# A change to a kernel

A Trainium2 kernel in Tile. Each change is traced through the code before it is run; then its result is given, and at the end why.

## The inputs

From the reference program:

~~~python
kernel_name = 'mk_hybrid_d1_jaxref_r8_484a71'
~~~

The reference program's inputs, by name, type and shape:

~~~text
L0_attn_a_x: float32 [4, 256, 512]
L0_attn_a_w_attn: float32 [1536, 512]
L0_attn_a_w_proj: float32 [512, 512]
L0_attn_a_adapter_wte: float32 [10, 512]
L0_attn_a_gating: float32 [1]
L0_attn_b_in_proj_w: float32 [18560, 512]
L0_attn_b_conv_w: float32 [10240, 1, 4]
L0_attn_b_conv_b: float32 [10240]
L0_attn_b_dt_bias: float32 [128]
L0_attn_b_A_log: float32 [128]
L0_attn_b_D: float32 [128]
L0_attn_b_norm_w: float32 [8192]
L0_attn_b_out_w: float32 [512, 8192]
L0_ffn_weight: float32 [512, 512]
L0_ffn_bias: float32 [512]
L0_ffn_centroids: float32 [64, 512]
L0_ffn_assignments: int32 [512]
~~~

## The kernel

This version passes the check below. Parts that the changes do not touch are left out, as marked.

~~~python
from contextlib import ExitStack
import numpy as np
import concourse.bass as bass
import concourse.tile as tile
from concourse import mybir
# ... lines 6 to 11 stand in the diff
AX = mybir.AxisListType
PSUM = bass.MemoryType.PSUM
DRAM = bass.MemoryType.DRAM
P = 128
B, L, C = 4, 256, 512
NT = B * L
TT = NT // P
KC = C // P
NH, HD = 32, 16
NA = 10
H, PD, N, G = 128, 64, 128, 8
INTER = H * PD
NB = INTER // P
GB = NB // G
NCL = 64
EPS = 1e-5
# ... lines 28 to 35 stand in the diff
NCOL = _at
NCOL_KEEP = COLS["tri"][1]
def constants():
    c = np.zeros((P, NCOL), np.float32)
    def put(name, v):
        c[: v.shape[0], COLS[name][0] : COLS[name][1]] = v
    r = np.arange(P)
    put("ident", np.eye(P, dtype=np.float32))
# ... lines 44 to 62 stand in the diff
@with_exitstack
def hybrid_kernel(
    ctx: ExitStack,
    tc: tile.TileContext,
    x_in, cst, wq, wk, wv, wte, wproj, gating,
    win, wdt, wout, nw, cw, cb, dskip, dtb, alog,
    ffw, ffb, cent, asg, out,
):
    nc = tc.nc
    load = nc.sync.dma_start
    keep = ctx.enter_context(tc.tile_pool(name="keep", bufs=1))
    dram = ctx.enter_context(tc.tile_pool(name="dram", bufs=1, space=DRAM))
    x = keep.tile([P, TT, C], F32, name="x")
    con = keep.tile([P, NCOL_KEEP], F32, name="con")
    xv = x_in.rearrange("(t p) c -> p t c", p=P)
    for t in range(TT):
        load(x[:, t, :], xv[:, t, :])
    load(con, cst[:, :NCOL_KEEP])
    ident = con[:, : COLS["ident"][1]]
    tri = con[:, COLS["tri"][0] : COLS["tri"][1]]
    eps = keep.tile([P, 1], F32, name="eps")
    nc.vector.memset(eps, EPS)
    ones = keep.tile([P, P], F32, name="ones")
    nc.vector.memset(ones, 1.0)
    def split(hl, v):
        nc.scalar.copy(hl[0], v)
        nc.vector.tensor_tensor(hl[1], v, hl[0].bitcast(F32), ALU.subtract)
    def mm3(o, ls, rs):
        n = len(ls)
        for k in range(n):
            (lh, ll), (rh, rl) = ls[k], rs[k]
            nc.tensor.matmul(o, lh, rh, start=(k == 0), stop=False)
            nc.tensor.matmul(o, lh, rl, start=False, stop=False)
            nc.tensor.matmul(o, ll, rh, start=False, stop=(k == n - 1))
    def layernorm(ps, xs):
        es = ExitStack()
        ln = es.enter_context(tc.tile_pool(name="ln", bufs=2))
        mv = ln.tile([P, TT, 2], F32, name="mv")
        rstd = ln.tile([P, TT], F32, name="rstd")
        for half in range(2):
            ts = range(half * 4, half * 4 + 4)
            hs = slice(half * 4, half * 4 + 4)
            for t in ts:
                st = ln.tile([P, 6], F32, name="st")
                nc.vector.bn_stats(st, x[:, t, :])
                nc.vector.bn_aggr(mv[:, t, :], st)
            nc.scalar.activation(rstd[:, hs], mv[:, hs, 1], AF.Sqrt, bias=eps)
            nc.vector.reciprocal(rstd[:, hs], rstd[:, hs])
            for t in ts:
                xn = ln.tile([P, C], F32, name="xn")
                nc.vector.tensor_scalar(
                    xn, x[:, t, :], mv[:, t, 0:1], rstd[:, t : t + 1], ALU.subtract, ALU.mult
                )
                tr = ps.tile([P, KC, P], F32, name="tr", tag="m")
                for k in range(KC):
                    nc.tensor.transpose(tr[:, k, :], xn[:, k * P : (k + 1) * P], ident)
                ts_ = slice(t * P, (t + 1) * P)
                if len(xs) == 1:
                    nc.scalar.copy(xs[0][:, :, ts_], tr)
                else:
                    split([v[:, :, ts_] for v in xs], tr)
        es.close()
    def attention():
# ... lines 126 to 132 stand in the diff
            ps_s = pool("a_s", 3, space=PSUM)
            ps_t = pool("a_t", 2, space=PSUM)
            ps_y = pool("a_y", 1, space=PSUM)
# ... lines 136 to 368 stand in the diff
            w1 = pool("f1", 1)
            p2 = pool("f2", 2)
            ps = pool("f_m", 3, space=PSUM)
            ps_l = pool("f_l", 2, space=PSUM)
            ps_c = pool("f_c", 1, space=PSUM)
            ffb_s = w1.tile([P, C], F32, name="ffb_s")
            load(ffb_s, ffb.to_broadcast([P, C]))
            idx_s = w1.tile([NCL, 1], F32, name="idx_s")
            load(idx_s, cst[:NCL, COLS["idx"][0] : COLS["idx"][1]])
            asg_i = w1.tile([NCL, C], I32, name="asg_i")
            load(asg_i, asg.to_broadcast([NCL, C]))
            onehot = w1.tile([NCL, C], F32, name="onehot")
            nc.vector.tensor_copy(onehot, asg_i)
            nc.vector.tensor_scalar(onehot, onehot, idx_s, None, ALU.is_equal)
            xs = [w1.tile([P, KC, NT], F32R, name=f"fx{i}") for i in range(2)]
            raw = w1.tile([P, KC, C], F32, name="ffw_r")
            load(raw, ffw)
            fw = [w1.tile([P, KC, C], F32R, name=f"ffw{i}") for i in range(2)]
            split(fw, raw)
            rawc = w1.tile([P, KC, NCL], F32, name="cent_r")
            load(rawc, cent)
            ce = [w1.tile([P, KC, NCL], F32R, name=f"cent{i}") for i in range(2)]
            split(ce, rawc)
            layernorm(ps, xs)
            hits = w1.tile([P, TT, NCL], F32, name="hits")
            qsel = w1.tile([P, TT], F32, name="qsel")
            dense = w1.tile([P, TT, C], F32, name="dense")
            cnt = ps_c.tile([NCL, P], F32, name="cnt", tag="cnt")
            for t in range(TT):
                rows = slice(t * P, (t + 1) * P)
                pl = ps_l.tile([P, NCL], F32, name="pl", tag="pl")
                mm3(pl, [[v[:, k, rows] for v in xs] for k in range(KC)],
                    [[v[:, k, :] for v in ce] for k in range(KC)])
                pd = ps.tile([P, C], F32, name="pd", tag="m")
                mm3(pd, [[v[:, k, rows] for v in xs] for k in range(KC)],
                    [[v[:, k, :] for v in fw] for k in range(KC)])
                nm = p2.tile([P, 1], F32, name="fnm")
                nc.vector.tensor_reduce(nm, pl, AX.X, ALU.max, negate=True)
                nc.vector.tensor_scalar(nm, nm, 10.0, None, ALU.mult)
                e = p2.tile([P, NCL], F32, name="fe")
                se = p2.tile([P, 1], F32, name="fse")
                nc.scalar.activation(e, pl, AF.Exp, bias=nm, scale=10.0, accum_out=se)
                nc.vector.reciprocal(se, se)
                nc.vector.tensor_scalar(hits[:, t, :], e, se, 0.01, ALU.mult, ALU.is_gt)
                nc.vector.tensor_reduce(qsel[:, t : t + 1], hits[:, t, :], AX.X, ALU.max)
                nc.vector.tensor_tensor(dense[:, t, :], pd, ffb_s, ALU.add)
            for t in range(TT):
                nc.tensor.matmul(
                    cnt, hits[:, t, :], ones, start=(t == 0), stop=(t == TT - 1)
                )
            csel = w1.tile([NCL, P], F32, name="csel")
            nc.vector.tensor_scalar(csel, cnt, 0.5, None, ALU.is_gt)
            pr = ps.tile([P, C], F32, name="pr", tag="m")
            nc.tensor.matmul(pr, csel, onehot, start=True, stop=True)
            rsel = w1.tile([P, C], F32, name="rsel")
            nc.vector.tensor_copy(rsel, pr)
            ov = out.rearrange("(t p) c -> p t c", p=P)
            for t in range(TT):
                nc.vector.scalar_tensor_tensor(
                    dense[:, t, :], dense[:, t, :], qsel[:, t : t + 1], rsel, ALU.mult, ALU.mult
                )
                if final:
                    nc.vector.tensor_tensor(dense[:, t, :], x[:, t, :], dense[:, t, :], ALU.add)
                    load(ov[:, t, :], dense[:, t, :])
                else:
                    nc.gpsimd.tensor_tensor(x[:, t, :], x[:, t, :], dense[:, t, :], ALU.add)
    def mixer():
        with ExitStack() as es:
            pool = lambda name, bufs, **kw: es.enter_context(tc.tile_pool(name=name, bufs=bufs, **kw))
            w1 = pool("m1", 1)
            pw = pool("mw", 3)
            ps = pool("m_m", 2, space=PSUM)
            ps_p = pool("m_p", 2, space=PSUM)
            ps_y = pool("m_y", 1, space=PSUM)
            NW = win.shape[0]
            raws, pieces = {}, {}
            xs = [w1.tile([P, KC, NT], F32R, name=f"mx{i}") for i in range(2)]
            def fetch(i):
                if i < NW and i not in raws:
                    raws[i] = pw.tile([P, KC, P], F32, name="wr", tag="wr", bufs=3)
                    load(raws[i], win[i])
            def prepare(i):
                for n in range(i, i + 3):
                    fetch(n)
                if i < NW and i not in pieces:
                    pieces[i] = [pw.tile([P, KC, P], F32R, name=f"w{j}", tag=f"w{j}") for j in range(2)]
                    split(pieces[i], raws.pop(i))
            def project(w):
                pp = ps_p.tile([P, NT], F32, name="pp", tag="pp")
                for half in range(2):
                    cols = slice(half * 512, half * 512 + 512)
                    mm3(pp[:, cols], [[v[:, k, :] for v in w] for k in range(KC)],
                        [[v[:, k, cols] for v in xs] for k in range(KC)])
# ... lines 462 to 481 left out
            with tc.tile_pool(name="dt", bufs=1) as dp:
# ... lines 483 to 510 left out
                first = cum.rearrange("p (b c i) -> p b c i", b=B, c=2)[:, :, 0, :]
# ... lines 512 to 514 left out
                for half in range(2):
                    for src, d in ((cum, 0), (dt, 1)):
                        tr = ps.tile([P, 4, P], F32, name="trd", tag="m")
# ... lines 518 to 527 left out
                tr = ps.tile([P, 4, P], F32, name="trd", tag="m")
# ... lines 529 to 531 left out
            p2 = pool("m2", 2)
            def conv(pp, ch, tag, bufs):
# ... lines 534 to 537 left out
                av = acc.rearrange("p (b t) -> p b t", b=B)
                pv = pp.rearrange("p (b t) -> p b t", b=B)
# ... lines 540 to 547 left out
            def scores(bt, ct):
                gm = p2.tile([P, B, 3, P], F32, name="gm", tag="gm")
                for b in range(B):
                    pg = ps.tile([P, 3, P], F32, name="pg", tag="m")
                    k0, k1 = bt[:, b * L : b * L + P], bt[:, b * L + P : (b + 1) * L]
                    q0, q1 = ct[:, b * L : b * L + P], ct[:, b * L + P : (b + 1) * L]
                    nc.tensor.matmul(pg[:, 0, :], k0, q0, start=True, stop=True)
                    nc.tensor.matmul(pg[:, 2, :], k0, q1, start=True, stop=True)
                    nc.tensor.matmul(pg[:, 1, :], k1, q1, start=True, stop=True)
                    nc.vector.tensor_tensor(gm[:, b], pg, tri.rearrange("p (s i) -> p s i", s=3), ALU.mult)
                return gm
            def rows(h):
# ... lines 560 to 579 left out
            def turned(n, x2):
                xd = p2.tile([P, TT, P], F32, name="xd", tag="xd", bufs=1)
                for half in range(2):
                    hs = slice(half * 4, half * 4 + 4)
                    tr = ps.tile([P, 4, P], F32, name="trx", tag="m")
                    for q in range(4):
                        c = half * 4 + q
                        nc.tensor.transpose(tr[:, q, :], x2[:, c * P : (c + 1) * P], ident)
                    nc.scalar.copy(xd[:, hs, :], tr)
                xv = xd.rearrange("p c (h d) -> p c h d", h=2)
                nc.gpsimd.tensor_tensor(
                    xv, xv, dt_t[:, :, 2 * n : 2 * n + 2].unsqueeze(3).to_broadcast([P, TT, 2, PD]),
                    ALU.mult,
                )
                return xd
            def product(xd, es2):
                py = ps_y.tile([P, B, L], F32, name="pyy", tag="pyy")
# ... lines 597 to 631 left out
            def root(sq):
                pq = ps.tile([P, TT], F32, name="pqs", tag="m")
# ... lines 634 to 637 left out
                rg = p2.tile([P, TT], F32, name="rg", tag="rg")
                nc.scalar.activation(rg, pq, AF.Sqrt, bias=eps, scale=1.0 / (GB * P))
                nc.vector.reciprocal(rg, rg)
                return rg
            def recall(g, t):
                hl = []
                for half in range(2):
                    r = p2.tile([P, 4, P], F32, name="gr", tag="gr", bufs=2)
                    load(r, spill[g % 2][half * 4 : half * 4 + 4, :, t * P : (t + 1) * P].rearrange("k p t -> p k t"))
                    s = [p2.tile([P, 4, P], F32R, name=f"gh{j}", tag=f"gh{j}", bufs=3) for j in range(2)]
                    split(s, r)
                    hl.append(s)
                return hl
            def finish(t, hl, ws, rg):
                po = ps.tile([P, C], F32, name="pog", tag="m")
                mm3(po, [[v[:, k % 4, :] for v in hl[k // 4]] for k in range(GB)],
                    [[v for v in ws[k]] for k in range(GB)])
                nc.vector.scalar_tensor_tensor(
                    x[:, t, :], po, rg[:, t : t + 1], x[:, t, :], ALU.mult, ALU.add
                )
            order = [("b", 0), ("c", 0)]
            for n in range(NB):
                order += [("x", n), ("g", n)]
                if n % GB == 6 and n // GB + 1 < G:
                    order.append(("b", n // GB + 1))
                if n % GB == 7 and n // GB + 1 < G:
                    order.append(("c", n // GB + 1))
            at = {v: i for i, v in enumerate(order)}
            def projected(kind, n):
                i = at[kind, n]
                prepare(i + 1)
                prepare(i + 2)
                return project(pieces.pop(i))
            prepare(0)
            prepare(1)
            bt = conv(projected("b", 0), NB, "gb", 3)
            ct = conv(projected("c", 0), NB + G, "gb", 3)
            gms = {0: scores(bt, ct)}
            rr = {h: rows(h) for h in range(2)}
            stage, sqs, wos, rgs, todo = {}, {}, {}, {}, []
            recalled = []
            PER = {1: 2, 2: 2, 3: 2, 4: 1, 5: 1}
            for i in range(NB + 8):
                g, gi = divmod(i, GB)
                if i < NB:
                    x2 = conv(projected("x", i), i, "x2", 2)
                if 1 <= i <= NB:
                    m = i - 1
                    px2, gt, xd, em = stage.pop(m)
                    py = product(xd, em)
                    sq = sqs.get(m // GB)
                    sqs[m // GB] = gated(m, px2, gt, py, sq)
                if i < NB:
                    pp = projected("g", i)
                    gt = p2.tile([P, NT], F32, name="gt", tag="gt", bufs=1)
                    nc.scalar.activation(gt, pp, AF.Silu)
                    em = []
                    for h in (2 * i, 2 * i + 1):
                        em.append(differences(h, rr.pop(h)))
                        if h + 2 < H:
                            rr[h + 2] = rows(h + 2)
                if gi == 0 and i >= GB:
                    rgs[g - 1] = root(sqs.pop(g - 1))
                    todo = [(g - 1, t) for t in range(TT)]
                for _ in range(PER.get(gi, 0)):
                    if recalled:
                        q, t, hl = recalled.pop(0)
                        finish(t, hl, wos[q], rgs[q])
                if i < NB:
                    xd = turned(i, x2)
                    if gi == 6 and g + 1 < G:
                        bt = conv(projected("b", g + 1), NB + g + 1, "gb", 3)
                    if gi == 7 and g + 1 < G:
                        ct = conv(projected("c", g + 1), NB + G + g + 1, "gb", 3)
                        gms[g + 1] = scores(bt, ct)
                    for e in em:
                        weighted(e, gms[g])
                    stage[i] = (x2, gt, xd, em)
                for _ in range(PER.get(gi + 1, 0)):
                    if todo:
                        q, t = todo.pop(0)
                        recalled.append((q, t, recall(q, t)))
                if gi >= 5 and g < G:
                    ks = {5: (0, 1, 2), 6: (3, 4, 5), 7: (6, 7)}[gi]
                    wos.setdefault(g, []).extend(out_weights(g, k) for k in ks)
    attention()
    ffn(False)
    mixer()
    ffn(True)
def arrange(inputs):
    f = {k[3:]: np.asarray(v) for k, v in inputs.items()}
# ... lines 729 to 737 stand in the diff
    for n in range(NB):
        order += [NB + n, n]
        g, gi = divmod(n, GB)
        if g + 1 < G and gi == 6:
            order.append(2 * NB + g + 1)
        if g + 1 < G and gi == 7:
            order.append(2 * NB + G + g + 1)
    blocks = wi[: (2 * NB + 2 * G) * P].reshape(-1, P, KC, P)[order]
    win = np.ascontiguousarray(blocks.transpose(0, 3, 2, 1))
    wo = f["attn_b_out_w"].T.reshape(NB, P, C)
    cw = f["attn_b_conv_w"].reshape(-1, P, 4).transpose(1, 0, 2)
# ... lines 749 to 756 stand in the diff
        "gating": f["attn_a_gating"].reshape(1, 1),
        "win": win,
        "wdt": turned(wi[(2 * NB + 2 * G) * P :]),
        "wout": wo,
        "nw": f["attn_b_norm_w"].reshape(NB, P).T,
        "cw": cw,
        "cb": f["attn_b_conv_b"].reshape(-1, P).T,
        "dskip": np.repeat(f["attn_b_D"], PD).reshape(NB, P).T,
        "dtb": f["attn_b_dt_bias"].reshape(H, 1),
        "alog": f["attn_b_A_log"].reshape(H, 1),
        "ffw": turned(f["ffn_weight"]),
        "ffb": f["ffn_bias"].reshape(1, C),
        "cent": turned(f["ffn_centroids"]),
        "asg": f["ffn_assignments"].reshape(1, C),
    }
    return {k: np.ascontiguousarray(v) for k, v in a.items()}
def kernel(**inputs):
    import concourse.bacc as bacc
    from concourse.bass_utils import run_bass_kernel_spmd
    nc = bacc.Bacc("TRN2", target_bir_lowering=False, num_devices=1)
    arrays, args = {}, []
    for name, a in arrange(inputs).items():
        arrays[f"in_{name}_dram"] = a
        args.append(
            nc.dram_tensor(
# ... lines 782 to 784 left out
    args.append(nc.dram_tensor("out_0_dram", (NT, C), F32, kind="ExternalOutput").ap())
# ... lines 786 to 788 left out
    return r.results[0]["out_0_dram"].reshape(B, L, C)
~~~

## The check

Each version is built for the chip and then run in the instruction-level simulator with its race detector on. The run must end, and the outputs must be finite and agree with the reference within bounds. A version can fail by a data race, a semaphore race, a deadlock, NaN or inf, wrong values, a read of memory that it has not written, or a refusal by the build. The simulator fills memory that was never written with NaN and refuses most reads of bytes that still belong to an earlier tile. Tile gives a tile its slot at its first write; tiles of one tag take their slots in the order in which the code first writes them, while other ready work may be reordered; a deadlock over slots is found when the kernel is built. The race detector takes semaphore waits and drains, with what follows from them, as order. Queue order serves between TensorE's matmuls and transposes, except in the row-tile case below; on another engine it does not order a compute instruction's write after an earlier compute instruction's read, whatever the distance. It also counts as data races, when nothing orders them, two engines on one PSUM bank and 32-partition quadrant, reads included; two matmuls from different row tiles of one tiling mode into one bank and quadrant; and two Pool instructions in which different Q7 cores both read or both write the same 16 partitions, the cores being counted from each operand's start partition. A wait on an engine's compute instruction covers its earlier compute instructions. Most reads of SBUF or PSUM bytes last written under another tensor's name are refused, padding included.

## Change 1, to the kernel above

~~~diff
--- before.py
+++ after.py
@@ -6,6 +6,7 @@
 from concourse._compat import with_exitstack
 F32 = mybir.dt.float32
 F32R = mybir.dt.float32r
+BF16 = mybir.dt.bfloat16
 I32 = mybir.dt.int32
 AF = mybir.ActivationFunctionType
 ALU = mybir.AluOpType
@@ -28,8 +29,8 @@
 COLS = {}
 _at = 0
 for _name, _w in (
-    ("ident", 128), ("tri", 384), ("neg", 128), ("fold", 128), ("dup", 128),
-    ("rq", 256), ("rk", 256), ("bdk", 4), ("bdv", 128), ("idx", 1),
+    ("ident", 128), ("tri", 384), ("neg", 128), ("rot", 128),
+    ("bdk", 2), ("bdv", 128), ("idx", 1),
 ):
     COLS[_name] = (_at, _at + _w)
     _at += _w
@@ -44,19 +45,16 @@
     upper = (r[None, :] >= r[:, None]).astype(np.float32)
     put("tri", np.concatenate([upper, upper, np.ones((P, P), np.float32)], 1))
     put("neg", np.where(r[None, :] > r[:, None], -1e30, 0.0).astype(np.float32))
-    slot = r[:, None] // 32 == r[None, :] // 32
-    put("fold", (slot & (r[:, None] % 16 == r[None, :] % 16)).astype(np.float32))
-    put("dup", (slot & (r[:, None] % 32 == r[None, :] % 16)).astype(np.float32))
     theta = (
         np.float32(1.0)
         / np.float32(10000.0) ** (np.arange(0, HD, 2, dtype=np.float32) / np.float32(HD))
     ).astype(np.float32)
     angle = np.outer(np.arange(L, dtype=np.float32), theta).astype(np.float32)
-    cos, sin = np.cos(angle).T, np.sin(angle).T
-    table = np.tile(np.concatenate([cos, cos, -sin, sin], 0), (4, 1)).astype(np.float32)
-    put("rq", table * np.float32(0.25))
-    put("rk", table)
-    put("bdk", (r[:, None] // 32 == np.arange(4)[None, :]).astype(np.float32))
+    cos, sin = np.cos(angle), np.sin(angle)
+    table = np.stack([np.concatenate([cos, cos], 1), np.concatenate([-sin, sin], 1)], 1)
+    table = np.stack([table * np.float32(0.25), table], 1).astype(np.float32)
+    put("rot", table.reshape(2, P, -1).transpose(1, 0, 2).reshape(P, -1))
+    put("bdk", (r[:, None] // NA == np.arange(2)[None, :]).astype(np.float32))
     put("bdv", (np.arange(80)[:, None] // NA == r[None, :] // HD).astype(np.float32))
     put("idx", r[:, None].astype(np.float32))
     return c
@@ -126,7 +124,7 @@
         with ExitStack() as es:
             pool = lambda name, bufs, **kw: es.enter_context(tc.tile_pool(name=name, bufs=bufs, **kw))
             w1 = pool("a_w", 1)
-            wk_ = pool("a_qkv", 1)
+            p1 = pool("a1", 1)
             p2 = pool("a2", 2)
             p3 = pool("a3", 3)
             ps = pool("a_m", 2, space=PSUM)
@@ -136,233 +134,303 @@
             acon = w1.tile([P, NCOL - NCOL_KEEP], F32, name="acon")
             load(acon, cst[:, NCOL_KEEP:])
             col = lambda name: acon[:, COLS[name][0] - NCOL_KEEP : COLS[name][1] - NCOL_KEEP]
-            wq_s = w1.tile([P, KC, 2 * C], F32, name="wq_s")
-            wk_s = w1.tile([P, KC, 2 * C], F32, name="wk_s")
-            wv_s = w1.tile([P, KC, C], F32, name="wv_s")
-            wp_s = w1.tile([P, KC, C], F32, name="wp_s")
-            wte_s = w1.tile([P, KC, 80], F32, name="wte_s")
+            rot = col("rot").rearrange("p (c f s d) -> p c f s d", c=2, f=2, s=2)
+            identb = w1.tile([P, P], BF16, name="identb")
+            nc.vector.tensor_copy(identb, ident)
+            negb = w1.tile([P, P], BF16, name="negb")
+            nc.vector.tensor_copy(negb, col("neg"))
             gate_s = w1.tile([P, 1], F32, name="gate_s")
+            load(gate_s, gating.to_broadcast([P, 1]))
+            def weights(name, src):
+                w = [w1.tile([P, KC, C], F32R, name=f"{name}{j}") for j in range(2)]
+                for k in range(KC):
+                    r = p2.tile([P, C], F32, name="ar", tag="ar")
+                    load(r, src[:, k, :])
+                    split([v[:, k, :] for v in w], r)
+                return w
+            mv = w1.tile([P, TT, 2], F32, name="amv")
+            rstd = w1.tile([P, TT], F32, name="arstd")
+            for t in range(TT):
+                st = p2.tile([P, 6], F32, name="ast")
+                nc.vector.bn_stats(st, x[:, t, :])
+                nc.vector.bn_aggr(mv[:, t, :], st)
+            nc.scalar.activation(rstd, mv[:, :, 1], AF.Sqrt, bias=eps)
+            nc.vector.reciprocal(rstd, rstd)
+            wq_s = weights("wq", wq)
+            wk_s = weights("wk", wk)
+            wv_s = weights("wv", wv)
+            def normed(t):
+                xn = p1.tile([P, C], F32, name="axn")
+                nc.vector.tensor_scalar(
+                    xn, x[:, t, :], mv[:, t, 0:1], rstd[:, t : t + 1], ALU.subtract, ALU.mult
+                )
+                tr = ps.tile([P, KC, P], F32, name="tr", tag="m")
+                for k in range(KC):
+                    nc.tensor.transpose(tr[:, k, :], xn[:, k * P : (k + 1) * P], ident)
+                xs = [p2.tile([P, KC, P], F32R, name=f"axs{j}", tag=f"axs{j}") for j in range(2)]
+                split(xs, tr)
+                return xs
+            def projected(xs, w):
+                pq = ps.tile([P, C], F32, name="pq", tag="m")
+                mm3(pq, [[v[:, k, :] for v in xs] for k in range(KC)],
+                    [[v[:, k, :] for v in w] for k in range(KC)])
+                return pq
+            def rotated(pq, c, f, name):
+                pv = pq.rearrange("p (h d) -> p h d", h=NH)
+                cos, sin = (
+                    rot[:, c, f, s, :].unsqueeze(1).to_broadcast([P, NH, HD]) for s in range(2)
+                )
+                t1 = p1.tile([P, NH, HD], F32, name="t1", tag="t1")
+                nc.vector.tensor_tensor(t1, pv, cos, ALU.mult)
+                t2 = p1.tile([P, NH, HD], F32, name="t2", tag="t2")
+                hd = HD // 2
+                nc.vector.tensor_tensor(t2[:, :, :hd], pv[:, :, hd:], sin[:, :, :hd], ALU.mult)
+                nc.vector.tensor_tensor(t2[:, :, hd:], pv[:, :, :hd], sin[:, :, hd:], ALU.mult)
+                r = p2.tile([P, NH, HD], F32, name=name, tag=name)
+                nc.gpsimd.tensor_tensor(r, t1, t2, ALU.add)
+                return r
+            NS = 3
+            stacks = [[w1.tile([P, 8, 4, HD], F32R, name=f"st{f}{i}") for i in range(NS)] for f in range(2)]
+            for f in range(2):
+                for v in stacks[f]:
+                    nc.gpsimd.memset(v.bitcast(F32), 0.0)
+            turn_at = [0, 0]
+            HI = (slice(0, 2), slice(0, 3, 2))
+            LO = (2, 1)
+            def stacked(src, f, n=P):
+                st = stacks[f][turn_at[f] % NS]
+                turn_at[f] += 1
+                v = src.unsqueeze(2)
+                nc.scalar.copy(st[:n, :, HI[f], :], v.to_broadcast([n, 8, 2, HD]))
+                nc.gpsimd.tensor_tensor(
+                    st[:n, :, LO[f], :], src, st[:n, :, 0, :].bitcast(F32), ALU.subtract
+                )
+                return st.rearrange("p h s d -> p (h s d)").bitcast(F32)
+            wte_s = p1.tile([P, KC, 80], F32, name="wte_s", tag="t2")
             load(wte_s, wte)
-            load(wk_s, wk)
-            load(wv_s, wv)
-            load(wq_s, wq)
-            load(gate_s, gating.to_broadcast([P, 1]))
-            load(wp_s, wproj)
-            pk = ps.tile([P, 8, NA], F32, name="pk", tag="m")
-            for blk in range(8):
-                for k in range(KC):
+            wt = [p1.tile([P, KC, 80], F32R, name=f"wt{j}") for j in range(2)]
+            split(wt, wte_s)
+            akbd = w1.tile([P, 4, 4, 2 * NA], F32R, name="akbd")
+            def adapter_weights():
+                pk = ps.tile([80, C], F32, name="pk", tag="m")
+                mm3(pk, [[v[:, k, :] for v in wt] for k in range(KC)],
+                    [[v[:, k, :] for v in wk_s] for k in range(KC)])
+                ak = p1.tile([80, NH, HD], F32, name="ak", tag="t1")
+                bdk = col("bdk")[:20].unsqueeze(1).unsqueeze(3).to_broadcast([20, NH // 2, 2, HD])
+                nc.vector.tensor_tensor(
+                    ak[:20].rearrange("p (b e) d -> p b e d", e=2),
+                    pk[:20].rearrange("p (b e d) -> p b e d", e=2, d=HD), bdk, ALU.mult,
+                )
+                for q in range(4):
+                    s = stacked(ak[:20, q * 8 : q * 8 + 8, :], 1, 20)
+                    tr = ps.tile([P, 4, 2 * NA], F32, name="tra", tag="m")
+                    for j in range(4):
+                        nc.tensor.transpose(tr[:, j, :], s[:20, j * P : (j + 1) * P], ident[:20, :20])
+                    nc.scalar.copy(akbd[:, q], tr)
+            avbd = w1.tile([80, 4, P], F32, name="avbd")
+            def adapter_values():
+                pv = ps.tile([80, C], F32, name="pv", tag="m")
+                mm3(pv, [[v[:, k, :] for v in wt] for k in range(KC)],
+                    [[v[:, k, :] for v in wv_s] for k in range(KC)])
+                nc.vector.tensor_tensor(
+                    avbd,
+                    pv.rearrange("p (s c) -> p s c", s=4),
+                    col("bdv")[:80].unsqueeze(1).to_broadcast([80, 4, P]),
+                    ALU.mult,
+                )
+            vs = [w1.tile([P, 2, C + HD], F32, name=f"av{i}") for i in range(2)]
+            for v in vs:
+                nc.gpsimd.memset(v[:, :, C:], 0.0)
+            qk, turned_ = {}, {}
+            def prepared(b):
+                for c in range(2):
+                    xs = normed(2 * b + c)
+                    yield
+                    for f, w in ((0, wq_s), (1, wk_s)):
+                        qk[b, c, f] = rotated(projected(xs, w), c, f, f"r{f}{c}")
+                        yield
+                    nc.scalar.copy(vs[b % 2][:, c, :C], projected(xs, wv_s))
+                    yield
+            def pieces(b, q):
+                out = []
+                for f in range(2):
+                    o = p2.tile([P, 4, L], F32R, name=f"pc{f}", tag=f"pc{f}")
+                    for c in range(2):
+                        s = stacked(qk[b, c, f][:, q * 8 : q * 8 + 8, :], f)
+                        tr = ps.tile([P, 4, P], F32, name="trp", tag="m")
+                        for j in range(4):
+                            nc.tensor.transpose(tr[:, j, :], s[:, j * P : (j + 1) * P], ident)
+                        cs = slice(c * P, (c + 1) * P)
+                        nc.scalar.copy(o[:, :, cs], tr) if f else nc.vector.tensor_copy(o[:, :, cs], tr)
+                    out.append(o)
+                turned_[b, q] = out
+                pa = ps.tile([P, 2, 8, NA], F32, name="pa", tag="m")
+                for c in range(2):
+                    for j in range(4):
+                        nc.tensor.matmul(
+                            pa[:, c, 2 * j : 2 * j + 2, :].rearrange("p h a -> p (h a)"),
+                            out[0][:, j, c * P : (c + 1) * P], akbd[:, q, j, :], start=True, stop=True,
+                        )
+                nc.scalar.copy(state[b]["as"][:, :, q * 8 : q * 8 + 8, :], pa)
+            state = {}
+            def begin(b):
+                state[b] = {
+                    "as": p1.tile([P, 2, NH, NA], F32, name="as"),
+                    "rs": p2.tile([P, 2, NH], F32, name="rs"),
+                    "y": p2.tile([P, 2, C], F32, name="y"),
+                }
+            def scores(b, u):
+                qT, kT = turned_[b, u // 2]
+                rs = state[b]["rs"]
+                es_ = [p2.tile([P, 4, (c + 1) * P], F32, name=f"e{c}", tag=f"e{c}") for c in range(2)]
+                for c in range(2):
+                    n = (c + 1) * P
+                    for pr in range(2):
+                        rows = slice(64 * pr, 64 * pr + 64)
+                        sc = ps_s.tile([P, 2, L], F32, name="sc", tag="sc")
+                        for j in range(2):
+                            blk = (u % 2) * 2 + j
+                            nc.tensor.matmul(
+                                sc[:, j, :], qT[rows, blk, c * P : (c + 1) * P], kT[rows, blk, :],
+                                start=True, stop=False,
+                            )
+                            nc.tensor.matmul(
+                                sc[:, j, n - P : n], identb, negb, start=False, stop=True
+                            )
+                        nm = p3.tile([P, 2], F32, name="nmx", tag="nmx")
+                        nc.vector.tensor_reduce(nm, sc[:, :, :n], AX.X, ALU.max, negate=True)
+                        for j in range(2):
+                            h = 4 * u + 2 * j + pr
+                            nc.scalar.activation(
+                                es_[c][:, 2 * j + pr, :], sc[:, j, :n], AF.Exp,
+                                bias=nm[:, j : j + 1], accum_out=rs[:, c, h : h + 1],
+                            )
+                return es_
+            def turn(es_):
+                e0, e1 = (
+                    p2.tile([P, 4, (2 - c) * P], F32, name=f"eT{c}", tag=f"eT{c}") for c in range(2)
+                )
+                for src, k, dst in (
+                    (es_[0], 0, e0[:, :, :P]), (es_[1], 0, e0[:, :, P:]), (es_[1], 1, e1)
+                ):
+                    pt = ps_t.tile([P, 4, P], F32, name="ptr", tag="pt")
+                    for j in range(4):
+                        nc.tensor.transpose(pt[:, j, :], src[:, j, k * P : (k + 1) * P], ident)
+                    nc.vector.tensor_copy(dst, pt)
+                return e0, e1
+            def weigh(b, u, eT):
+                v = vs[b % 2]
+                py = ps_y.tile([P, L], F32, name="py", tag="py")
+                for j in range(4):
+                    h = 4 * u + j
                     nc.tensor.matmul(
-                        pk[:, blk, :], wk_s[:, k, blk * P : (blk + 1) * P], wte_s[:, k, :NA],
-                        start=(k == 0), stop=(k == KC - 1),
+                        py[32 * j : 32 * j + 32, :], v[:, 0, h * HD : h * HD + 32], eT[0][:, j, :],
+                        start=True, stop=False,
                     )
-            ak = w1.tile([P, 8, NA], F32, name="ak")
-            nc.vector.tensor_copy(ak, pk)
-            pk2 = ps.tile([P, 8, NA], F32, name="pk2", tag="m")
-            nc.tensor.matmul(
-                pk2.rearrange("p b a -> p (b a)"), col("dup"), ak.rearrange("p b a -> p (b a)"),
-                start=True, stop=True,
-            )
-            akbd = w1.tile([P, 8, 4, NA], F32, name="akbd")
-            nc.vector.tensor_copy(ak, pk2)
-            nc.vector.tensor_tensor(
-                akbd,
-                ak.unsqueeze(2).to_broadcast([P, 8, 4, NA]),
-                col("bdk").unsqueeze(1).unsqueeze(3).to_broadcast([P, 8, 4, NA]),
-                ALU.mult,
-            )
-            pv = ps.tile([80, C], F32, name="pv", tag="m")
-            for k in range(KC):
-                nc.tensor.matmul(
-                    pv, wte_s[:, k, :], wv_s[:, k, :], start=(k == 0), stop=(k == KC - 1)
-                )
-            avbd = w1.tile([80, 4, P], F32, name="avbd")
-            nc.vector.tensor_tensor(
-                avbd,
-                pv.rearrange("p (s c) -> p s c", s=4),
-                col("bdv")[:80].unsqueeze(1).to_broadcast([80, 4, P]),
-                ALU.mult,
-            )
-            xnT = w1.tile([P, KC, NT], F32, name="xnT")
-            layernorm(ps, [xnT])
-            rq = col("rq").unsqueeze(1).to_broadcast([P, 2, L])
-            rk = col("rk").unsqueeze(1).to_broadcast([P, 2, L])
-            for hb in range(2):
-                toks = slice(hb * 512, hb * 512 + 512)
-                qs = wk_.tile([P, 8, 512], F32, name="qs")
-                kr = wk_.tile([P, 8, 512], F32, name="kr")
-                v = wk_.tile([P, 4, C], F32, name="v")
-                for blk in range(8):
-                    pq = ps.tile([P, 512], F32, name="pq", tag="m")
-                    for k in range(KC):
-                        nc.tensor.matmul(
-                            pq, wk_s[:, k, blk * P : (blk + 1) * P], xnT[:, k, toks],
-                            start=(k == 0), stop=(k == KC - 1),
-                        )
-                    kc = p2.tile([P, 512], F32, name="kc")
-                    nc.vector.tensor_tensor(
-                        kc.rearrange("p (b t) -> p b t", b=2),
-                        pq.rearrange("p (b t) -> p b t", b=2), rk, ALU.mult,
+                for j in range(4):
+                    h = 4 * u + j
+                    nc.tensor.matmul(
+                        py[32 * j : 32 * j + 32, P:], v[:, 1, h * HD : h * HD + 32], eT[1][:, j, :],
+                        start=False, stop=True,
                     )
-                    pq = ps.tile([P, 512], F32, name="pq", tag="m")
-                    for k in range(KC):
-                        nc.tensor.matmul(
-                            pq, wq_s[:, k, blk * P : (blk + 1) * P], xnT[:, k, toks],
-                            start=(k == 0), stop=(k == KC - 1),
-                        )
-                    nc.vector.tensor_tensor(
-                        qs[:, blk, :].rearrange("p (b t) -> p b t", b=2),
-                        pq.rearrange("p (b t) -> p b t", b=2), rq, ALU.mult,
+                ys = p2.tile([P, L], F32, name="ys")
+                nc.scalar.copy(ys, py)
+                return ys
+            def gathered(b, u, ys):
+                tr = ps.tile([P, 2, 4, 32], F32, name="try", tag="m")
+                for c in range(2):
+                    nc.tensor.transpose(
+                        tr[:, c].rearrange("p h d -> p (h d)"), ys[:, c * P : (c + 1) * P], ident
                     )
-                    pf = ps.tile([P, 512], F32, name="pf", tag="m")
-                    nc.tensor.matmul(pf, col("fold"), kc, start=True, stop=True)
-                    nc.scalar.copy(kr[:, blk, :], pf)
-                for tt in range(4):
-                    t = hb * 4 + tt
-                    pq = ps.tile([P, 512], F32, name="pq", tag="m")
-                    for k in range(KC):
-                        nc.tensor.matmul(
-                            pq, xnT[:, k, t * P : (t + 1) * P], wv_s[:, k, :],
-                            start=(k == 0), stop=(k == KC - 1),
-                        )
-                    nc.scalar.copy(v[:, tt, :], pq)
-                state = {}
-                def begin(tt):
-                    pa = ps.tile([P, NH, NA], F32, name="pa", tag="m")
-                    for blk in range(8):
-                        nc.tensor.matmul(
-                            pa[:, blk * 4 : blk * 4 + 4, :].rearrange("p h a -> p (h a)"),
-                            qs[:, blk, tt * P : (tt + 1) * P],
-                            akbd[:, blk].rearrange("p h a -> p (h a)"),
-                            start=True, stop=True,
-                        )
-                    nm = p2.tile([P, NH], F32, name="nm")
-                    nc.vector.tensor_reduce(nm, pa, AX.X, ALU.max, negate=True)
-                    ea = p2.tile([P, NH, NA], F32, name="ea")
-                    nc.vector.tensor_tensor(
-                        ea, pa, nm.unsqueeze(2).to_broadcast([P, NH, NA]), ALU.add
-                    )
-                    nc.scalar.activation(ea, ea, AF.Exp, scale=float(4.0 / np.sqrt(np.float32(C))))
-                    sa = p2.tile([P, NH], F32, name="sa")
-                    nc.vector.tensor_reduce(sa, ea, AX.X, ALU.add)
-                    nc.vector.reciprocal(sa, sa)
-                    nc.vector.tensor_scalar(sa, sa, gate_s, None, ALU.mult)
-                    nc.vector.tensor_tensor(
-                        ea, ea, sa.unsqueeze(2).to_broadcast([P, NH, NA]), ALU.mult
-                    )
+                st = state[b]
+                ry = p2.tile([P, 2, 4], F32, name="ry")
+                nc.vector.reciprocal(ry, st["rs"][:, :, 4 * u : 4 * u + 4])
+                nc.vector.tensor_tensor(
+                    st["y"][:, :, 64 * u : 64 * u + 64].rearrange("p c (h d) -> p c h d", h=4),
+                    tr[:, :, :, :HD], ry.unsqueeze(3).to_broadcast([P, 2, 4, HD]), ALU.mult,
+                )
+            def ended(b):
+                st = state.pop(b)
+                sc = st["as"].rearrange("p c h a -> p (c h) a")
+                wide = lambda v: v.unsqueeze(2).to_broadcast([P, 2 * NH, NA])
+                nm = p1.tile([P, 2 * NH], F32, name="anm")
+                nc.vector.tensor_reduce(nm, sc, AX.X, ALU.max, negate=True)
+                ea = p1.tile([P, 2 * NH, NA], F32, name="ea")
+                nc.gpsimd.tensor_tensor(ea, sc, wide(nm), ALU.add)
+                yield
+                nc.scalar.activation(ea, ea, AF.Exp, scale=float(4.0 / np.sqrt(np.float32(C))))
+                sa = p1.tile([P, 2 * NH], F32, name="asum")
+                nc.vector.tensor_reduce(sa, ea, AX.X, ALU.add)
+                nc.vector.reciprocal(sa, sa)
+                nc.vector.tensor_scalar(sa, sa, gate_s, None, ALU.mult)
+                nc.gpsimd.tensor_tensor(ea, ea, wide(sa), ALU.mult)
+                yield
+                for c in range(2):
+                    y = st["y"][:, c, :]
                     pt = ps.tile([80, 4, P], F32, name="pt", tag="m")
                     for s in range(4):
+                        h = c * NH + s * 8
                         nc.tensor.transpose(
-                            pt[:, s, :], ea[:, s * 8 : s * 8 + 8, :].rearrange("p h a -> p (h a)"), ident
+                            pt[:, s, :], ea[:, h : h + 8, :].rearrange("p h a -> p (h a)"), ident
                         )
-                    paT = p2.tile([80, 4, P], F32, name="paT")
+                    paT = p1.tile([80, 4, P], F32, name="paT")
                     nc.scalar.copy(paT, pt)
-                    rs = p2.tile([P, NH], F32, name="rs")
-                    state[tt] = {"paT": paT, "rs": rs}
-                def scores(tt, heads):
-                    b, it = divmod(tt, 2)
-                    n = P * (it + 1)
-                    nh = len(heads)
-                    sc = ps_s.tile([P, nh, n], F32, name="sc", tag="sc")
-                    for u, h in enumerate(heads):
-                        blk, s = divmod(h, 4)
-                        rows = slice(32 * s, 32 * s + 32)
-                        nc.tensor.matmul(
-                            sc[:, u, :],
-                            qs[rows, blk, tt * P : (tt + 1) * P],
-                            kr[rows, blk, b * L : b * L + n],
-                            start=True, stop=True,
-                        )
-                    nc.vector.tensor_tensor(
-                        sc[:, :, n - P :], sc[:, :, n - P :],
-                        col("neg").unsqueeze(1).to_broadcast([P, nh, P]), ALU.add,
-                    )
-                    nm = p3.tile([P, nh], F32, name="nmx", tag="nmx")
-                    nc.vector.tensor_reduce(nm, sc, AX.X, ALU.max, negate=True)
-                    e = p3.tile([P, nh, n], F32, name="e", tag="e")
-                    rs = state[tt]["rs"]
-                    for u, h in enumerate(heads):
-                        nc.scalar.activation(
-                            e[:, u, :], sc[:, u, :], AF.Exp, bias=nm[:, u : u + 1],
-                            accum_out=rs[:, h : h + 1],
-                        )
-                    return e
-                def turn(tt, heads, e):
-                    it = tt % 2
-                    nh = len(heads)
-                    pt = ps_t.tile([P, nh, it + 1, P], F32, name="ptr", tag="pt")
-                    for u in range(nh):
-                        for jt in range(it + 1):
-                            nc.tensor.transpose(
-                                pt[:, u, jt, :], e[:, u, jt * P : (jt + 1) * P], ident
-                            )
-                    eT = p3.tile([P, nh, it + 1, P], F32, name="eT", tag="eT")
-                    nc.scalar.copy(eT, pt)
-                    return eT
-                def weigh(tt, heads, eT, first):
-                    b, it = divmod(tt, 2)
-                    if first:
-                        state[tt]["y"] = ps_y.tile([P, C], F32, name="py", tag="py")
-                    py = state[tt]["y"]
-                    for u, h in enumerate(heads):
-                        for jt in range(it + 1):
-                            nc.tensor.matmul(
-                                py[:, h * HD : (h + 1) * HD],
-                                eT[:, u, jt, :],
-                                v[:, b * 2 + jt, h * HD : (h + 1) * HD],
-                                start=(jt == 0), stop=(jt == it),
-                            )
-                def end(tt):
-                    t = hb * 4 + tt
-                    st = state.pop(tt)
-                    ry = p2.tile([P, NH], F32, name="ry")
-                    nc.vector.reciprocal(ry, st["rs"])
-                    y = p2.tile([P, C], F32, name="y")
-                    nc.vector.tensor_tensor(
-                        y.rearrange("p (h d) -> p h d", h=NH),
-                        st["y"].rearrange("p (h d) -> p h d", h=NH),
-                        ry.unsqueeze(2).to_broadcast([P, NH, HD]), ALU.mult,
-                    )
                     pa = ps.tile([P, C], F32, name="pya", tag="m")
                     for s in range(4):
                         nc.tensor.matmul(
-                            pa[:, s * P : (s + 1) * P], st["paT"][:, s, :], avbd[:, s, :],
+                            pa[:, s * P : (s + 1) * P], paT[:, s, :], avbd[:, s, :],
                             start=True, stop=True,
                         )
                     nc.vector.tensor_tensor(y, y, pa, ALU.add)
+                    yield
                     tr = ps.tile([P, KC, P], F32, name="tr", tag="m")
                     for k in range(KC):
                         nc.tensor.transpose(tr[:, k, :], y[:, k * P : (k + 1) * P], ident)
-                    yT = p2.tile([P, KC, P], F32, name="yT")
-                    nc.scalar.copy(yT, tr)
+                    yT = [p1.tile([P, KC, P], F32R, name=f"yT{j}") for j in range(2)]
+                    split(yT, tr)
+                    yield
                     po = ps.tile([P, C], F32, name="po", tag="m")
-                    for k in range(KC):
-                        nc.tensor.matmul(
-                            po, yT[:, k, :], wp_s[:, k, :], start=(k == 0), stop=(k == KC - 1)
-                        )
+                    mm3(po, [[v[:, k, :] for v in yT] for k in range(KC)],
+                        [[v[:, k, :] for v in wp_s] for k in range(KC)])
+                    t = 2 * b + c
                     nc.vector.tensor_tensor(x[:, t, :], x[:, t, :], po, ALU.add)
-                todo = []
-                for tt in range(4):
-                    if tt % 2:
-                        sets = [[(2 * q + u) * 4 + s for u in range(2)] for q in range(4) for s in range(4)]
-                    else:
-                        sets = [[(4 * q + u) * 4 + s for u in range(4)] for q in range(2) for s in range(4)]
-                    for i, heads in enumerate(sets):
-                        todo.append((tt, heads, i == 0, i == len(sets) - 1))
-                es_, eTs = {}, {}
-                for i in range(len(todo) + 3):
-                    if i < len(todo):
-                        tt, heads, first, last = todo[i]
-                        if first:
-                            begin(tt)
-                        es_[i] = scores(tt, heads)
-                    if 2 <= i < len(todo) + 2:
-                        tt, heads, first, last = todo[i - 2]
-                        eTs[i - 2] = turn(tt, heads, es_.pop(i - 2))
-                    if i >= 3:
-                        tt, heads, first, last = todo[i - 3]
-                        weigh(tt, heads, eTs.pop(i - 3), first)
-                        if last:
-                            end(tt)
+                    yield
+            for _ in prepared(0):
+                pass
+            adapter_weights()
+            adapter_values()
+            wp_s = weights("wp", wproj)
+            jobs = []
+            n = B * 8
+            es_, eTs, yss = {}, {}, {}
+            for i in range(n + 3):
+                if i < n:
+                    b, u = divmod(i, 8)
+                    if u == 0:
+                        begin(b)
+                        pieces(b, 0)
+                        if b + 1 < B:
+                            jobs.append(prepared(b + 1))
+                    es_[i] = scores(b, u)
+                if 1 <= i <= n:
+                    eTs[i - 1] = turn(es_.pop(i - 1))
+                if 2 <= i <= n + 1:
+                    b, u = divmod(i - 2, 8)
+                    yss[i - 2] = weigh(b, u, eTs.pop(i - 2))
+                if 3 <= i:
+                    b, u = divmod(i - 3, 8)
+                    gathered(b, u, yss.pop(i - 3))
+                    if u == 7:
+                        jobs.append(ended(b))
+                if i < n and i % 2 == 0 and (i // 2) % 4 < 3:
+                    b, u = divmod(i, 8)
+                    pieces(b, u // 2 + 1)
+                for j in list(jobs):
+                    if next(j, 0) == 0:
+                        jobs.remove(j)
+            for j in jobs:
+                for _ in j:
+                    pass
     def ffn(final):
         with ExitStack() as es:
             pool = lambda name, bufs, **kw: es.enter_context(tc.tile_pool(name=name, bufs=bufs, **kw))
@@ -729,9 +797,6 @@
     def turned(w):
         return np.ascontiguousarray(w.T.reshape(-1, P, w.shape[0]).transpose(1, 0, 2))
     wa = f["attn_a_w_attn"]
-    r = np.arange(2 * C)
-    head, d = r // 32, r % 32
-    slots = head * HD + np.where(d < HD, d, (d - HD + HD // 2) % HD)
     wte = np.tile(f["attn_a_adapter_wte"], (8, 1))
     wi = f["attn_b_in_proj_w"]
     order = [2 * NB, 2 * NB + G]
@@ -749,8 +814,8 @@
     a = {
         "x": f["attn_a_x"].reshape(NT, C),
         "cst": constants(),
-        "wq": turned(wa[:C][slots]),
-        "wk": turned(wa[C : 2 * C][slots]),
+        "wq": turned(wa[:C]),
+        "wk": turned(wa[C : 2 * C]),
         "wv": turned(wa[2 * C :]),
         "wte": turned(wte),
         "wproj": turned(f["attn_a_w_proj"]),
~~~

### Trace

1. Hunks in order.
- `BF16` is added.
- `COLS` drops fold, dup, rq and rk, adds `rot` (128), and narrows `bdk` to 2.
- `constants` builds a token-major rotary table and sets `bdk` to `r // NA`.
- Pool `a_qkv` becomes `a1` (`p1`, bufs 1).
- The attention body is rewritten: F32R split weights, `stacks`, `prepared`/`pieces`/`scores`/`turn`/`weigh`/`gathered`/`ended`, and generator jobs. PSUM tags are m(2), sc(3), pt(2) and py(1), all within one bank each, 8 banks in total.
- `arrange` drops the `slots` permutation, so wq and wk are `[P,KC,512]`.

2. Table. `table` has shape (256, f2, s2, 16). `reshape(2,P,64).transpose(1,0,2)` gives 128 columns ordered c f s d, which matches `rot`. `t2[:hd] = pv[hd:]*(-sin)` and `t2[hd:] = pv[:hd]*sin`. The old slots used `(d-16+8)%16` with -sin, sin, so the rotation is the same.

3. Stacks. For q, HI is slots 0 and 1 and LO is 2, giving (hi, hi, lo, 0). For k, HI is slots 0 and 2 and LO is 1, giving (hi, lo, hi, 0). The contraction yields hh+hl+lh. Slot 3 is memset to zero and never rewritten. Block j of 128 columns holds heads 2j and 2j+1, 64 rows each. `adapter_weights` uses k-stacks 0, 1, 2, 0 on rows :20 only and transposes `s[:20]`. Tile orders the reuse of stack 0.

4. Adapter keys. `wte` is tiled 8 times, so rows 0..9 and 10..19 are both the keys. `bdk` keeps rows 0..9 for even heads and 10..19 for odd heads. Column group e of `akbd` is therefore nonzero only on head e's 64 rows, and `pa[:, c, 2j:2j+2]` gets heads 8q+2j+e. The scale is unchanged. `wte_s` takes tag `t2` after `prepared`'s code is defined, but before it runs. It is read by `split(wt, ...)` and released before the first `t2` write.

5. `scores` heads. At u=3, q=1 and blk=2+j. The head is 8+2(2+j)+pr = 12+2j+pr = 4u+2j+pr, which agrees with `h`. `sc[:, j, :]` spans L=256, so two j fill the 2 KiB bank. The order is j0 start, j0 mask add, j1 start, j1 mask add. The j1 start clears j0's bits only after j0's group is finished. At c=0, columns 128..255 are written and never read.

6. Row tiles in `sc`. The score matmul has K=64 at partition 0 or 64. The mask matmul `identb, negb` has K=128, a different tiling mode, so the rule on row tiles of one mode does not cover that pair. Both j of one `sc` share `rows`, and each pr allocates its own `sc`. Can pr=0 and pr=1 meet in one bank through slot reuse? The reuse waits on the release, which follows the Exp reads, and those reads waited on TensorE. That orders them.

7. `weigh`. Four starts write `py[32j:32j+32, :]`, one quadrant each. The Trainium skill, "PSUM — Partial Sum Buffer", states that a first matmul clears bits only in the quadrants it writes. Hence the second loop's `start=False` on `P:` accumulates. Each is K=128, so these are column tiles and not row tiles. At h=31 the slice is `496:528`, inside C+HD=528, and the tail is memset. `gathered` keeps `:HD`. `e0[:, :, :P]` holds (query 0, key 0), `e0[:, :, P:]` holds (query 1, key 0), and `e1` holds (query 1, key 1), which is the causal set.

8. Lifetimes.
- `prepared(1)` is queued at i=0 and advances once per trip: normed, q, k, v for c=0 at i=0..3, and for c=1 at i=4..7. It is complete before `pieces(1,0)` at i=8.
- `r{f}{c}` has 2 slots, and `pieces(0,3)` runs at i=4.
- At i=8 `prepared(2)` writes `r00` at i=9 over batch 0's slot, whose reads ended at i=4.
- `vs[0]` is rewritten by `prepared(2)` at i=11. The last `weigh` of batch 0 is at i=9.
- `pc` has 2 slots. `pieces(0,2)` at i=2 reuses q=0's slot, last read at i=1.
- `pieces` runs at i=0, 2, 4; i=6 is skipped because 3<3 is false.

9. Tag `as`, in `p1` with bufs 1. `begin(1)` at i=8 creates a new `as`, and `pieces(1,0)` writes it at once by `nc.scalar.copy(state[b]["as"]..., pa)`. Batch 0's `as` is read only in `ended(0)`, which is appended at i=10 and run that trip by `tensor_reduce(nm, sc...)` and the gpsimd add. The write at i=8 needs the slot released by readers traced at i=10. Is there a cycle?

10. The readers depend only on `as0`, complete since i=4, and on the slots `anm` and `ea`, which are free for b=0. They are ready work and may be scheduled ahead of their trace position. The release of `as0` therefore does not depend on the i=8 copy. While that copy waits, it holds `pa`, one m slot. The readers use no PSUM, so they do not need that slot.

11. The same question for b=1→2. The write of `as2` at i=16 needs `ended(1)`'s first segment. That segment needs the `ea` slot of `ended(0)`, last read by the `pt` transposes in its segment 6: i=10 seg 1, 11 seg 2, 12–14 c=0, 15 `pt` for c=1. Those m tiles are traced before the i=16 `pa`, so the tag-m order permits them. `anm` was freed at i=10. No cycle forms, and b=2→3 is the same pattern shifted by 8. With bufs 2, `y` of batch 2 is first written at i=19, and `ended(0)` finishes at i=17. `rs` of batch 0 is last read at i=10 and is next written at i=16.

12. Pool neighbours. `rotated`'s add, `stacked`'s subtract and the `ea` ops all start at partition 0, so each core keeps its own partitions. The `[:20]` form uses cores 0–1 on the same partitions.

13. Legality. `akbd` and `pc` are written as F32R by compute copies, and the matmul operands pair F32R with F32R. The `stacks` are written as F32R and then transposed through an F32 bitcast. The printed passing code never writes F32R from Pool, so whether the build accepts the LO subtract cannot be settled from these lines. `nc.vector.tensor_tensor(t1, pv, cos)` has one PSUM input.

14. SBUF, in KiB per partition.
- keep: 16+2+0.5 = 18.6.
- w1: weights 64, stacks 12, vs 8.25, akbd 1.25, avbd 2, acon 1.5, bf16 0.5, about 90.
- p1: axn 2, t1 2, t2 2, wt 2.5, as 2.5, ea 2.5, paT 2, yT 4, about 20.
- p2, two slots each: ar 4, axs 8, r 16, pc 16, y 8, e 12, eT 12, ys 2, small tiles 1, giving 79.
The total is about 207.6, near the limit of roughly 208.

15. The same sum in bytes, with 32-byte padding.
- keep: 16384+2048+32+512 = 18976.
- w1: 65536+12288+8448+1280+2048+1568+512+32+64+32 = 91808.
- p1: 6144+2560+2560+2560+2048+4096+512 = 20480.
- p2: 79872+rs 512+ast 64+ry 64 = 80512. The 78 KiB of large tiles is 79872.
- p3: 96.
The total is 211872 against about 208 KiB (212992), so it fits by about 1,000 bytes.

16. Weighing. The index arithmetic, PSUM bits and initial writes close. The riskiest access is the i=8 write to `as` ahead of the old tile's readers. It closes because `tensor_reduce(nm, sc, ...)` and the `ea` add in `ended` need nothing traced after that write. The open risks are a build deadlock there, the thin SBUF margin and the F32R write from Pool. None is shown to fail, so a pass is expected.

Verdict before the run: it passes the check (chance of passing: 57 in 100).

### Result

The version passed the check.

## Why change 1 passed

A near version failed with a data race:

~~~text
PsumBankConflict: PSUM bank conflict (core 0): PE WRITE(sc_471) and the earlier PE WRITE(sc_471) both use PSUM bank 2, partitions 0-31, and nothing orders them: the earlier instruction is PE instruction #145 and engine PE is only synchronized with PE instructions through #136. PSUM collision: two Tensor Engine matmuls from different row tiles (stationary operands at SBUF partitions 0 and 64, tiling mode 64x128) write the same PSUM bank quadrant (partitions 0-127 and 0-127) without ordering. The PE array runs different row tiles of one tiling mode concurrently; on trn2 this is NRT error 1004 (PSUM_COLLISION) at 4 or more fp32 columns per matmul and silently wrong sums at 1-2 columns.
[cut]
~~~

From that version to this one:

~~~diff
--- before.py
+++ after.py
@@ -287,8 +287,8 @@
                     n = (c + 1) * P
                     for pr in range(2):
-                        blk = (u % 2) * 2 + pr
+                        rows = slice(64 * pr, 64 * pr + 64)
                         sc = ps_s.tile([P, 2, L], F32, name="sc", tag="sc")
                         for j in range(2):
-                            rows = slice(64 * j, 64 * j + 64)
+                            blk = (u % 2) * 2 + j
                             nc.tensor.matmul(
                                 sc[:, j, :], qT[rows, blk, c * P : (c + 1) * P], kT[rows, blk, :],
@@ -301,7 +301,7 @@
                         nc.vector.tensor_reduce(nm, sc[:, :, :n], AX.X, ALU.max, negate=True)
                         for j in range(2):
-                            h = 4 * u + 2 * pr + j
+                            h = 4 * u + 2 * j + pr
                             nc.scalar.activation(
-                                es_[c][:, 2 * pr + j, :], sc[:, j, :n], AF.Exp,
+                                es_[c][:, 2 * j + pr, :], sc[:, j, :n], AF.Exp,
                                 bias=nm[:, j : j + 1], accum_out=rs[:, c, h : h + 1],
                             )
~~~

The exposed place is the score tile `sc`. At `[P, 2, L]` fp32 it is 512 columns, one bank, and both `j` score matmuls write it over all 128 partitions.

The deciding rule comes from the message: two matmuls from different row tiles of one tiling mode may not write one bank and quadrant unordered, and queue order does not count. The Trainium skill, "PSUM — Partial Sum Buffer", agrees and reports error 1004 for such writes.

The near version set `rows = slice(64 * j, 64 * j + 64)` inside the `j` loop. One `sc` then took stationary operands at partitions 0 and 64, the 64x128 pair that the message names on `sc_471` in bank 2. The race detector did not take the `identb, negb` matmul issued between them as order.

This version sets `rows = slice(64 * pr, 64 * pr + 64)` ahead of the `sc` allocation, so the score matmuls of each tile share one row tile and `j` selects `blk`, not `rows`. `h = 4 * u + 2 * j + pr` keeps the head numbering matched.

With three slots, a reused bank does change row tile. That write waits for the Exp reads of the earlier tile, which waited on TensorE. The earlier kernel was safe the same way: each head set shared one `s`. The chip was not run.

The trace in hindsight. Step 6 decided it: both `j` share `rows`, each `pr` has its own `sc`, and slot reuse is ordered through the Exp reads.

Two slips, neither affecting the outcome. Step 4, "after `prepared`'s code is defined": the `wte_s` line stands before `def prepared`. Step 14, "16+2+0.5 = 18.6": the sum is 18.5; step 15's 18976 bytes is right.

Step 15's total of 211872 recounts, but its limit of 212992 rests on an approximate 208 KiB. Step 10 rested on the scheduler moving ready work ahead.

The result settles three doubts for the build and simulator: no slot deadlock on `as`, SBUF fits, and the F32R write from Pool is accepted. On the chip these are not run.

To carry over. When a change packs several matmuls with K below 128 into one PSUM tile, check that their stationary operands start at the same partition. A different row slice in the same tiling mode that writes the same bank and quadrant needs its own tile, a wait or an explicit drain, since TensorE queue order does not cover row tiles of one tiling mode.
